# A change to a kernel

A Trainium2 kernel in raw Bass. Each change is traced through the code before it is run; then its result is given, and at the end why.

## The inputs

From the reference program:

~~~python
kernel_name = 'mk_hybrid_d1_jaxref_r8_55ced4'
~~~

The reference program's inputs, by name, type and shape:

~~~text
L0_attn_a_x: float32 [8, 256, 256]
L0_attn_a_nu_log: float32 [32]
L0_attn_a_theta_log: float32 [32]
L0_attn_a_B_re: float32 [32, 256]
L0_attn_a_B_im: float32 [32, 256]
L0_attn_a_C_re: float32 [256, 32]
L0_attn_a_C_im: float32 [256, 32]
L0_attn_a_D: float32 [256]
L0_attn_b_Wq: float32 [256, 256]
L0_attn_b_bq: float32 [256]
L0_attn_b_Wk: float32 [256, 256]
L0_attn_b_bk: float32 [256]
L0_attn_b_Wv: float32 [256, 256]
L0_attn_b_bv: float32 [256]
L0_attn_b_Wo: float32 [256, 256]
L0_attn_b_bo: float32 [256]
L0_ffn_W_up: float32 [1024, 256]
L0_ffn_W_gate: float32 [1024, 256]
L0_ffn_W_down: float32 [256, 1024]
~~~

## The kernel

This version passes the check below. Parts that the changes do not touch are left out, as marked.

~~~python
import concourse.bass as bass
from concourse import mybir
from contextlib import ExitStack
def hybrid_block_kernel(nc, x, nu, theta, b_re, b_im, c_re, c_im, dvec,
                        wq, bq, wk, bk, wv, bv, wo, bo, w_up, w_gate, w_down, out):
    F32, F16, BF16, I32 = mybir.dt.float32, mybir.dt.float16, mybir.dt.bfloat16, mybir.dt.int32
    ALU, ACT, AX = mybir.AluOpType, mybir.ActivationFunctionType, mybir.AxisListType
    P = 128
    B, T, D = x.shape
    TT = T // P
    KD = D // P
    FE = w_up.shape[1]
    NE = FE // P
    H = 16
    HD = D // H
    HT = P // HD
    NST = b_re.shape[1]
    HG = 4
    NG = H // HG
# ... lines 20 to 32 left out
    with ctx:
        def sb(name, shape, dt):
            return ctx.enter_context(nc.sbuf_tensor(name, shape, dt))
        def sem(name):
            return ctx.enter_context(nc.semaphore(name))
# ... lines 38 to 48 left out
        bo_b = sb("bo_b", [P, D], F32)
        d_b = sb("d_b", [P, D], F32)
        bu_w = sb("bu_w", [P, KD, 2, 4 * NST], F32)
        c_w = sb("c_w", [P, D], F32)
# ... lines 53 to 58 left out
        rot_in = sb("rot_in", [P, 2, T], F32)
# ... lines 60 to 74 left out
        turn = sb("turn", [P, 3, T], F32)
        sin_t = sb("sin_t", [P, T], F32)
        cos_t = sb("cos_t", [P, T], F32)
# ... lines 78 to 83 stand in the diff
        xd = sb("xd", [P, TT, D], F32)
        h = [sb(f"h{n}", [P, TT, D], F32) for n in range(4)]
        stats = sb("stats", [P, 4, TT, 6], F32)
        mv = sb("mv", [P, 4, TT, 2], F32)
        vs = sb("vs", [P, 4, TT], F32)
        rstd = sb("rstd", [P, 4, TT], F32)
        hT = {n: sb(f"h{n}T", [P, KD, T], F32) for n in (0, 2)}
        hT_hi = {n: sb(f"h{n}T_hi", [P, KD, T], F16) for n in (1, 3)}
        hT_lo = {n: sb(f"h{n}T_lo", [P, KD, T], F16) for n in (1, 3)}
        rec = sb("rec", [P, 4, T], F32)
        rec_o = sb("rec_o", [P, T], F32)
# ... lines 95 to 97 left out
        hid_hi = sb("hid_hi", [P, NE, T], F16)
        hid_lo = sb("hid_lo", [P, NE, T], F16)
# ... lines 100 to 104 left out
        v_s = sb("v_s", [P, TT, H, 2 * HD], F32)
        nmax = sb("nmax", [P, TT, H], F32)
        nmax_r = sb("nmax_r", [P, TT, H], F32)
        nmax_p = sb("nmax_p", [P, TT, 3, H], BF16)
# ... lines 109 to 111 left out
        rsum = sb("rsum", [P, TT, H], F32)
        o = sb("o", [P, TT, D], F32)
        oT = sb("oT", [P, KD, T], F32)
        scratch = nc.dram_tensor("qk_parts", (3, 2 * KD, P, T), BF16, kind="Internal").ap()
        ffn_ps = [ctx.enter_context(nc.psum_tensor(f"ffn_ps{n}", [P, 2, T], F32)) for n in range(3)]
# ... lines 117 to 123 stand in the diff
        s_const = sem("constants_ready")
        s_abs = sem("weight_abs_sums")
        s_tot = sem("weight_totals")
# ... lines 127 to 137 left out
        s_x = sem("x_in")
        s_st0 = [sem(f"stats{n}_ready") for n in range(4)]
        s_mv = [sem(f"moments{n}_ready") for n in range(4)]
# ... lines 141 to 144 left out
        s_hi = [sem(f"norm{n}T_copied") for n in range(4)]
        s_lo = {n: sem(f"norm{n}T_low_ready") for n in (1, 3)}
# ... lines 147 to 149 left out
        s_rot = sem("inputs_rotated")
        s_rec = sem("recurrence_steps")
        s_y = sem("recurrence_out_done")
        s_x1 = sem("x1_ready")
        s_ug = [sem(f"up_gate{f}_done") for f in range(2)]
        s_th = [sem(f"tanh{f}_done") for f in range(2)]
        s_up1 = [sem(f"gated_up{f}_ready") for f in range(2)]
        s_hid = [sem(f"hidden{f}_ready") for f in range(2)]
        s_hhi = [sem(f"hidden{f}_high_ready") for f in range(2)]
        s_hlo = [sem(f"hidden{f}_low_ready") for f in range(2)]
        s_dn = [sem(f"down{f}_done") for f in range(2)]
        s_res = [sem(f"ffn{f}_residual_ready") for f in range(2)]
        s_qk = sem("qk_done")
        s_v = sem("v_done")
        s_vr = sem("v_ready")
        s_qkb = sem("biased_qk_ready")
# ... lines 166 to 169 left out
        s_max = sem("max_done")
# ... lines 171 to 174 left out
        s_lt = sem("logits_t_done")
        s_exp = sem("exp_done")
        s_msk = sem("masked")
        s_pv = sem("pv_done")
        s_uc = sem("heads_copied")
        s_ut = sem("heads_turned")
        s_rs = sem("row_sums_inverted")
# ... lines 182 to 187 stand in the diff
        s_out = sem("out_written")
        N2 = 2 * NG
        small = [
            (d_b[:, :], dvec.partition_broadcast(P)),
            (c_w[0:NST, :], c_re), (c_w[NST:2 * NST, :], c_im),
            (c_w[2 * NST:3 * NST, :], c_im), (c_w[3 * NST:4 * NST, :], c_re),
            (bq_c[:, :], bq), (bk_c[:, :], bk),
            (bv_b[:, :], bv.partition_broadcast(P)), (bo_b[:, :], bo.partition_broadcast(P)),
# ... lines 196 to 200 left out
        for half in range(2):
            for m, src in enumerate((b_re, b_im, b_im, b_re)):
                c0 = 2 * NST * half + NST * (m % 2)
                small.insert(0, (bu_w[:, :, m // 2, c0:c0 + NST], src.rearrange("(k p) n -> p k n", p=P)))
        def settled(eng):
            eng.nop(nofuse=True)
        block = ctx.enter_context(nc.Block())
        @block.sync
        def _(sp):
            x_v = x.rearrange("b (t p) d -> b p t d", p=P)
            o_v = out.rearrange("b (t p) d -> b p t d", p=P)
            sp.dma_start(nu_c[:, :], nu).then_inc(s_nu, 16)
            sp.dma_start(th_c[:, :], theta).then_inc(s_nu, 16)
            sp.dma_start(xin[:, :, :], x_v[0]).then_inc(s_x, 16)
            for dst, src in small[:13]:
                sp.dma_start(dst, src).then_inc(s_w, 16)
            for m, w in enumerate((w_up, w_gate, w_down)):
                sp.dma_start(w_f[m][:, :].rearrange("p (k e) -> p k e", e=w.shape[1]),
                             w.rearrange("(k p) e -> p k e", p=P)).then_inc(s_wf[m], 16)
            for dst, src in small[13:]:
                sp.dma_start(dst, src).then_inc(s_w, 16)
            def load_x(q):
# ... lines 223 to 232 stand in the diff
                        sp.dma_start(stack[c * HD:(c + 1) * HD].rearrange("i (k g) t -> i k (g t)", k=KD),
                                     scratch[part, base:base + KD].rearrange("k (i g) t -> i k (g t)", g=HT)
                                     ).then_inc(s_st, 16)
            def max_rows(q):
                sp.wait_ge(s_ms, q + 1)
                for a in range(3):
                    sp.dma_start(q_st[CR + a:CR + a + 1], nmax_t[a * H:(a + 1) * H]).then_inc(s_mr, 16)
# ... lines 240 to 263 stand in the diff
            n = [0]
            def link(ins):
# ... lines 266 to 275 left out
            def norm_rstd(n_, q):
                pool.wait_ge(s_mv[n_], q + 1)
                settled(pool)
                g.tensor_scalar(vs[:, n_], mv[:, n_, :, 1], LN_EPS, NORM_SCALE[n_] ** -2,
                                ALU.add, ALU.mult).then_inc(s_vs[n_], 1)
                pool.wait_ge(s_vs[n_], q + 1)
                g.tensor_tensor(rstd[:, n_], vs[:, n_], expo[:, 0:1].to_broadcast([P, TT]),
                                ALU.pow).then_inc(s_rstd[n_], 1)
            def skip(q):
                pool.wait_ge(s_h[0], q + 1)
                for t in range(TT):
                    g.tensor_tensor(xd[:, t], h[0][:, t], d_b[:, :], ALU.mult).then_inc(s_dh, 1)
                for t in range(TT):
                    pool.wait_ge(s_dh, q * TT + t + 1)
                    g.tensor_tensor(xd[:, t], xd[:, t], xin[:, t], ALU.add).then_inc(s_xd, 1)
            def hidden_low(f, q, u):
# ... lines 292 to 303 stand in the diff
                for m, blocks in enumerate((v[:, 0:HG * T].rearrange("p (h q) -> p h q", h=HG)[:, :, 0:P],
                                            v[:, HG * T:SLOT].rearrange("p (h q) -> p h q", h=HG))):
                    pool.wait_ge(s_exp, q * N2 + 2 * k + m + 1)
                    settled(pool)
                    g.affine_select(out=blocks, in_=blocks, compare_op=ALU.is_ge, fill=0.0, base=0,
                                    pattern=[[0, HG], [1, P]], channel_multiplier=-1).then_inc(s_msk, 1)
            norm_rstd(0, 0)
# ... lines 311 to 320 left out
            skip(0)
            g.memset(v_s[:, :, :, :], 1.0)
            g.memset(k_st[:, :, :], 1.0).then_inc(s_const, 1)
# ... lines 324 to 357 stand in the diff
        def _(act):
            a = nc.scalar
            def copy_hT(n, q):
                act.wait_ge(s_tr[n], q + 1)
                dst = hT[n] if n in hT else hT_hi[n]
                a.copy(dst[:, :, :], side[n][:, :].rearrange("p (k t) -> p k t", k=KD)).then_inc(s_hi[n], 1)
            def tanh(f, q, e):
                act.wait_ge(s_ug[f], q * NE + e + 1)
                if e >= 3:
                    act.wait_ge(s_up1[f], q * NE + e - 2)
                a.activation(th[:, e % 3], ffn_ps[e % 3][:, 0], ACT.Tanh, scale=k_tanh[:, 0:1]).then_inc(s_th[f], 1)
# ... lines 369 to 375 stand in the diff
                        high(f, q, e // 2 - 1)
                if es[-1] == NE - 1:
                    high(f, q, NE // 2 - 1)
            def split_qk(q):
# ... lines 380 to 386 left out
                ins.then_inc(s_qkb, 1)
                act.wait_ge(s_qkb, q + 1)
                a.copy(parts[:, 0], qk[:, :, :]).then_inc(s_p0, 1)
            def part1(q):
                act.wait_ge(s_r1, q + 1)
                a.copy(parts[:, 1], qk_r[:, :, :]).then_inc(s_p1, 1)
            def max_turned(q):
                act.wait_ge(s_mt, q + 1)
                a.copy(nmax_t[:, :], att_side[0:3 * H, 0:P].bitcast(BF16)).then_inc(s_ms, 1)
            def exp(q, k):
                if k >= 2:
                    act.wait_ge(s_pv, q * NG + k - 1)
                for m, (c0, c1, src) in enumerate((
                        (0, HG * T, att_ps[:, 0:2, :].rearrange("p a b -> p (a b)")),
                        (HG * T, SLOT, att_ps[:, 2, :]))):
                    act.wait_ge(s_lt, q * N2 + 2 * k + m + 1)
                    a.activation(pexp[:, k % 2, c0:c1], src, ACT.Exp).then_inc(s_exp, 1)
            def copy_heads(q, half):
                act.wait_ge(s_pv, q * NG + 2 * half + 2)
                a.copy(uT[:, half], att_side[:, :]).then_inc(s_uc, 1)
            def copy_oT(q):
                act.wait_ge(s_ot, q + 1)
                a.copy(oT[:, :, :], att_ps[:, 2, :].rearrange("p (k t) -> p k t", k=KD)).then_inc(s_oT, 1)
# ... lines 410 to 417 left out
            copy_hT(0, 0)
# ... lines 419 to 423 left out
            act.wait_ge(s_w, 16 * len(small))
            a.activation(bq4[:, :], bq_c[:, :], ACT.Copy, scale=HD ** -0.5).then_inc(s_bq, 1)
# ... lines 426 to 472 stand in the diff
            n = [0]
            def link(ins):
# ... lines 475 to 477 left out
            def moments(m, q, src):
                for t in range(TT):
                    ins = v.bn_stats(stats[:, m, t], src[:, t])
                ins.then_inc(s_st0[m], 1)
                dve.wait_ge(s_st0[m], q + 1)
                settled(dve)
                for t in range(TT):
                    ins = v.bn_aggr(mv[:, m, t], stats[:, m, t])
                ins.then_inc(s_mv[m], 1)
            def normalise(m, q, src):
                dve.wait_ge(s_rstd[m], q + 1)
                for t in range(TT):
                    ins = v.tensor_scalar(h[m][:, t], src[:, t], mv[:, m, t, 0:1], rstd[:, m, t:t + 1],
                                          ALU.subtract, ALU.mult)
                ins.then_inc(s_h[m], 1)
            def low(m, q):
                dve.wait_ge(s_hi[m], q + 1)
                v.tensor_tensor(hT_lo[m][:, :, :], side[m][:, :].rearrange("p (k t) -> p k t", k=KD),
# ... lines 496 to 503 stand in the diff
                v.tensor_tensor_scan(rec[:, 3], decay[:, :], rec[:, 2], 0.0, ALU.mult, ALU.add).then_inc(s_rec, 1)
                dve.wait_ge(s_rec, q * 2 + 1)
                v.tensor_tensor(rec_o[:, :], rec[:, 3], rot_out[:, :], ALU.mult).then_inc(s_rec, 1)
# ... lines 507 to 513 stand in the diff
                for e in es:
                    dve.wait_ge(s_th[f], q * NE + e + 1)
                    if e >= 4 and e % 2 == 0:
                        dve.wait_ge(s_hlo[f], q * (NE // 2) + e // 2 - 1)
                    v.scalar_tensor_tensor(up1[:, e % 2], th[:, e % 3], 1.0, ffn_ps[e % 3][:, 0],
                                           ALU.add, ALU.mult).then_inc(s_up1[f], 1)
                    dve.wait_ge(s_up1[f], q * NE + e + 1)
                    v.scalar_tensor_tensor(hid[:, (e // 2) % 2, e % 2], up1[:, e % 2], KHID, ffn_ps[e % 3][:, 1],
                                           ALU.mult, ALU.mult).then_inc(s_hid[f], 1)
            def ffn_residual(f, q, src, dst):
                dve.wait_ge(s_dn[f], q + 1)
                v.scalar_tensor_tensor(dst[:, :, :].rearrange("p t d -> p (t d)"), ffn_side[:, :], k_down[:, 1:2],
                                       src[:, :, :].rearrange("p t d -> p (t d)"),
                                       ALU.mult, ALU.add).then_inc(s_res[f], 1)
            def take_v(q):
                dve.wait_ge(s_v, q + 1)
                for t in range(TT):
                    ins = v.tensor_tensor(v_s[:, t, :, 0:HD],
                                          att_ps[:, 2, t * D:(t + 1) * D].rearrange("p (h d) -> p h d", h=H),
                                          bv_b[:, :].rearrange("p (h d) -> p h d", h=H), ALU.add)
                ins.then_inc(s_vr, 1)
            def rest1(q):
                dve.wait_ge(s_p0, q + 1)
                v.tensor_tensor(qk_r[:, :, :], qk[:, :, :], parts[:, 0], ALU.subtract).then_inc(s_r1, 1)
            def part2(q):
                dve.wait_ge(s_p1, q + 1)
                v.tensor_tensor(parts[:, 2], qk_r[:, :, :], parts[:, 1], ALU.subtract).then_inc(s_p2, 1)
            def row_max(q, g):
                hs = slice(g * HG, (g + 1) * HG)
                dve.wait_ge(s_s, q * N2 + 2 * g + 1)
                v.tensor_reduce(nmax[:, 1, hs], att_ps[:, 0:2, :].rearrange("p a (h k) -> p (a h) k", k=T), AX.X,
                                ALU.max, negate=True).then_inc(s_max, 1)
                dve.wait_ge(s_s, q * N2 + 2 * g + 2)
                v.tensor_reduce(nmax[:, 0, hs], att_ps[:, 2, :].rearrange("p (h k) -> p h k", k=P), AX.X,
                                ALU.max, negate=True).then_inc(s_max, 1)
            def max_parts(q):
                dve.wait_ge(s_max, q * N2 + N2)
# ... lines 551 to 557 left out
            def normalise_heads(q, half):
# ... lines 559 to 567 left out
            def residual3(q):
                dve.wait_ge(s_wo, q + 1)
                dve.wait_ge(s_xbo, q + 1)
                v.tensor_tensor(x3[:, :, :].rearrange("p t d -> p (t d)"), att_side[:, :],
                                x2b[:, :, :].rearrange("p t d -> p (t d)"), ALU.add).then_inc(s_x3, 1)
                dve.wait_ge(s_x3, q + 1)
# ... lines 574 to 577 left out
            v.tensor_scalar(col[:, 2:3], col[:, 0:1], -1.0, -1.0, ALU.mult, ALU.add).then_inc(s_mag, 1)
# ... lines 579 to 593 left out
            dve.wait_ge(s_x, 16)
# ... lines 595 to 597 left out
            v.tensor_scalar(col[:, 4:5], col[:, 11:12], 1.0, 0.0, ALU.add, ALU.max).then_inc(s_omg, 1)
# ... lines 599 to 607 left out
            def quantise(m, q):
# ... lines 609 to 611 left out
                v.tensor_scalar(whalf[:, 0, m:m + 1], wscale[:, m:m + 1], 0.5, None, ALU.mult)
                link(v.tensor_scalar(whalf[:, 1, m:m + 1], wscale[:, m:m + 1], -0.5, None, ALU.mult))
# ... lines 614 to 618 left out
            recurrence(0)
            residual1(0)
            moments(1, 0, x1)
            quantise(0, wu_q)
            quantise(1, wg_q)
            v.tensor_scalar(k_tanh[:, :], wscale[:, 0:1], 0.5 / UP, None, ALU.mult).then_inc(s_tab, 1)
            link(v.tensor_scalar(k_down[:, 0:1], wscale[:, 0:1], wscale[:, 1:2], 2.0, ALU.mult, ALU.mult))
            normalise(1, 0, x1)
            low(1, 0)
            hidden(0, 0, range(2))
            quantise(2, wd_q)
# ... lines 630 to 686 stand in the diff
            t_ = nc.tensor
            def transpose_norm(m, q):
                pe.wait_ge(s_h[m], q + 1)
                for t in range(TT):
                    for c in range(KD):
                        ins = t_.transpose(side[m][:, c * T + t * P:c * T + (t + 1) * P],
                                           h[m][:, t, c * P:(c + 1) * P], ident[:, :])
                ins.then_inc(s_tr[m], 1)
            def input_maps(q):
# ... lines 696 to 708 stand in the diff
                m = 2 * f + 1
                if es[0] == 0:
                    pe.wait_ge(s_hi[m], q + 1)
                    pe.wait_ge(s_lo[m], q + 1)
                for e in es:
                    if e >= 3:
                        pe.wait_ge(s_hid[f], q * NE + e - 2)
                    for j, w in enumerate((wu_q, wg_q)):
                        for c in range(KD):
                            for part, src in enumerate((hT_hi[m], hT_lo[m])):
                                ins = t_.matmul(ffn_ps[e % 3][:, j], w[:, c, e * P:(e + 1) * P], src[:, c],
                                                start=(c == 0 and part == 0), stop=(c == KD - 1 and part == 1))
                    ins.then_inc(s_ug[f], 1)
            def down(f, q, t):
                if t == 0:
                    pe.wait_ge(s_hlo[f], q * (NE // 2) + NE // 2)
                for e in range(NE):
                    for part, src in enumerate((hid_hi, hid_lo)):
                        ins = t_.matmul(ffn_side[:, t * D:(t + 1) * D], src[:, e, t * P:(t + 1) * P], wd_q[:, e],
# ... lines 728 to 734 stand in the diff
                        for c in range(KD):
# ... lines 736 to 741 stand in the diff
                                        wv_s[:, c], start=(c == 0), stop=(c == KD - 1))
                ins.then_inc(s_v, 1)
            def scores(q, g):
                if g == 0:
                    pe.wait_ge(s_st, q * 192 + 192)
                    pe.wait_ge(s_vr, q + 1)
                else:
                    pe.wait_ge(s_max, q * N2 + 2 * g - 1)
                m2 = causal[:, :].unsqueeze(1).to_broadcast([P, 2, P])
                for j in range(HG // 2):
                    t_.matmul(att_ps[:, j, :].rearrange("p (h k) -> p h k", h=2)[:, :, P:T], ident_b[:, :], m2,
                              start=True, stop=False, skip_group_check=True)
                    for hh in range(2):
                        hd = g * HG + 2 * j + hh
                        ins = t_.matmul(att_ps[:, j, hh * T:(hh + 1) * T], q_st[0:CR, hd, P:T], k_st[0:CR, hd],
                                        start=False, stop=(hh == 1), skip_group_check=True)
                ins.then_inc(s_s, 1)
                if g:
                    pe.wait_ge(s_max, q * N2 + 2 * g)
# ... lines 761 to 768 left out
            def turn_max(q):
                pe.wait_ge(s_mp, q * 4 + 4)
                settled(pe)
                for t in range(TT):
                    ins = t_.transpose(att_side[0:3 * H, t * P // 2:(t + 1) * P // 2].bitcast(BF16),
                                       nmax_p[:, t].rearrange("p a h -> p (a h)"), ident_b[:, :])
                ins.then_inc(s_mt, 1)
            def logits_t(q, g):
                if g == 0:
                    pe.wait_ge(s_mr, q * 48 + 48)
                    pe.wait_ge(s_max, q * N2 + N2)
                else:
                    pe.wait_ge(s_exp, q * N2 + 2 * g - 1)
# ... lines 782 to 785 left out
                ins.then_inc(s_lt, 1)
                if g:
                    pe.wait_ge(s_exp, q * N2 + 2 * g)
# ... lines 789 to 792 left out
                ins.then_inc(s_lt, 1)
            def weigh_v(q, g):
                pe.wait_ge(s_msk, q * N2 + 2 * g + 2)
# ... lines 796 to 806 left out
                ins.then_inc(s_pv, 1)
            def turn_heads(q, half):
                pe.wait_ge(s_uc, q * 2 + half + 1)
                pe.wait_ge(s_exp, q * N2 + N2)
# ... lines 811 to 816 left out
            def turn_back(q):
                pe.wait_ge(s_on, q * 2 + 2)
                for t in range(TT):
                    for c in range(KD):
                        ins = t_.transpose(att_ps[:, 2, c * T + t * P:c * T + (t + 1) * P],
                                           o[:, t, c * P:(c + 1) * P], ident[:, :])
                ins.then_inc(s_ot, 1)
            def project_out(q):
                pe.wait_ge(s_oT, q + 1)
                for t in range(TT):
                    for c in range(KD):
                        ins = t_.matmul(att_side[:, t * D:(t + 1) * D], oT[:, c, t * P:(t + 1) * P], wo_s[:, c],
                                        start=(c == 0), stop=(c == KD - 1))
                ins.then_inc(s_wo, 1)
# ... lines 831 to 833 left out
            input_maps(0)
            pe.wait_ge(s_const, 2)
            for m in range(3):
                pe.wait_ge(s_abs, m + 1)
                t_.matmul(ffn_ps[m][:, 0, 0:1], ones[:, :], wsum[:, m:m + 1], start=True, stop=True).then_inc(s_tot, 1)
            output_map(0)
            transpose_norm(1, 0)
            pe.wait_ge(s_quant, 2)
            up_gate(0, 0, range(2))
            pe.wait_ge(s_quant, 3)
            up_gate(0, 0, range(2, NE))
# ... lines 845 to 915 stand in the diff
            down(1, B - 1, 1)
def kernel(**inputs):
# ... lines 918 to 943 left out
~~~

## The check

Each version is built for the chip and then run in the instruction-level simulator with its race detector on. The run must end, and the outputs must be finite and agree with the reference within bounds. A version can fail by a data race, a semaphore race, a deadlock, NaN or inf, wrong values, a read of memory that it has not written, or a refusal by the build. The simulator fills memory that was never written with NaN and refuses most reads of bytes that still belong to an earlier tile.

## Change 1, to the kernel above

~~~diff
--- before.py
+++ after.py
@@ -78,6 +78,7 @@
         xin = sb("xin", [P, TT, D], F32)
         x1 = sb("x1", [P, TT, D], F32)
         x2 = sb("x2", [P, TT, D], F32)
+        x2_held = sb("x2_held", [P, TT, D], F32)
         x2b = sb("x2b", [P, TT, D], F32)
         x3 = sb("x3", [P, TT, D], F32)
         x4 = sb("x4", [P, TT, D], F32)
@@ -117,7 +118,7 @@
         att_ps = ctx.enter_context(nc.psum_tensor("att_ps", [P, 3, 512], F32))
         att_side = ctx.enter_context(nc.psum_tensor("att_side", [P, 512], F32))
         ffn_side = ctx.enter_context(nc.psum_tensor("ffn_side", [P, 512], F32))
-        side = [ffn_side, ffn_side, att_side, ffn_side]
+        side = [att_side, ffn_side, att_side, ffn_side]
         s_nu = sem("nu_theta_in")
         s_w = sem("weights_in")
         s_wf = [sem(f"ffn_weight{m}_in") for m in range(3)]
@@ -182,6 +183,7 @@
         s_on = sem("heads_normalised")
         s_ot = sem("attention_turned_back")
         s_oT = sem("attention_ready")
+        s_x2h = sem("x2_copied")
         s_xbo = sem("bias_added")
         s_wo = sem("wo_done")
         s_x3 = sem("x3_ready")
@@ -223,10 +225,11 @@
                 sp.wait_ge(s_xd, q * TT)
                 sp.wait_ge(s_h[0], q)
                 sp.dma_start(xin[:, :, :], x_v[q]).then_inc(s_x, 16)
-            def stacks(q):
+            def write_parts(q):
                 sp.wait_ge(s_p2, q + 1)
                 sp.dma_start(scratch.rearrange("a k p t -> p (a k) t"),
                              parts[:, :, :, :].rearrange("p a k t -> p (a k) t")).then_inc(s_sw, 16)
+            def stacks(q):
                 sp.wait_ge(s_sw, q * 16 + 16)
                 for c in range(6):
                     for stack, part, base in ((q_st, Q_PART[c], 0), (k_st, K_PART[c], KD)):
@@ -240,24 +243,32 @@
             def store(q):
                 sp.wait_ge(s_res[1], q + 1)
                 sp.dma_start(o_v[q], x4[:, :, :]).then_inc(s_out, 16)
-                sp.wait_ge(s_out, q * 16 + 16)
-                settled(sp)
+            def trip(b, att=True, qkv=True, load=True, ffn=True):
+                if load:
+                    load_x(b + 3)
+                if att:
+                    max_rows(b)
+                if qkv:
+                    write_parts(b + 1)
+                if ffn:
+                    store(b - 1)
+                if qkv:
+                    if att:
+                        sp.wait_ge(s_lt, b * N2 + N2)
+                        settled(sp)
+                    if ffn:
+                        sp.wait_ge(s_out, b * 16)
+                    settled(sp)
+                    stacks(b + 1)
             load_x(1)
-            stacks(0)
-            load_x(2)
-            max_rows(0)
-            with nc.sync.Fori(1, B - 2) as b:
-                stacks(b)
-                store(b - 1)
-                load_x(b + 2)
-                max_rows(b)
-            stacks(B - 2)
-            store(B - 3)
-            max_rows(B - 2)
-            stacks(B - 1)
-            store(B - 2)
-            max_rows(B - 1)
+            trip(-1, att=False, ffn=False)
+            trip(0, ffn=False)
+            with nc.sync.Fori(1, B - 3) as b:
+                trip(b)
+            for b in range(B - 3, B):
+                trip(b, load=False, qkv=b + 1 < B)
             store(B - 1)
+            sp.wait_ge(s_out, B * 16)
         @block.gpsimd
         def _(pool):
             g = nc.gpsimd
@@ -292,12 +303,18 @@
                 pool.wait_ge(s_hhi[f], q * (NE // 2) + u + 1)
                 g.tensor_tensor(hid_lo[:, 2 * u:2 * u + 2], hid[:, u % 2], hid_hi[:, 2 * u:2 * u + 2],
                                 ALU.subtract).then_inc(s_hlo[f], 1)
+            def hold(q):
+                pool.wait_ge(s_res[0], q + 1)
+                if not isinstance(q, int) or q > 0:
+                    pool.wait_ge(s_xbo, q)
+                settled(pool)
+                g.tensor_copy(x2_held[:, :, :], x2[:, :, :]).then_inc(s_x2h, 1)
             def add_bias(q, first):
-                pool.wait_ge(s_res[0], q + 1)
+                pool.wait_ge(s_x2h, q + 1)
                 if not first:
                     pool.wait_ge(s_x3, q)
                 for t in range(TT):
-                    ins = g.tensor_tensor(x2b[:, t], x2[:, t], bo_b[:, :], ALU.add)
+                    ins = g.tensor_tensor(x2b[:, t], x2_held[:, t], bo_b[:, :], ALU.add)
                 ins.then_inc(s_xbo, 1)
             def mask(q, k):
                 v = pexp[:, k % 2]
@@ -324,34 +341,46 @@
             norm_rstd(1, 0)
             for u in range(NE // 2):
                 hidden_low(0, 0, u)
-            norm_rstd(2, 0)
-            def trip(b, first=False, last=False):
-                if not last:
-                    norm_rstd(0, b + 1)
-                    skip(b + 1)
-                add_bias(b, first)
-                if not first:
-                    for u in range(NE // 2):
-                        hidden_low(1, b - 1, u)
-                if not last:
-                    norm_rstd(1, b + 1)
-                    hidden_low(0, b + 1, 0)
-                    hidden_low(0, b + 1, 1)
-                mask(b, 0)
-                mask(b, 1)
-                if not last:
-                    hidden_low(0, b + 1, 2)
-                mask(b, 2)
-                if not last:
-                    hidden_low(0, b + 1, 3)
-                mask(b, 3)
-                if not last:
+            def trip(b, att=True, qkv=True, rec=True, ffn=True):
+                if ffn:
+                    norm_rstd(3, b - 1)
+                if rec:
+                    norm_rstd(0, b + 2)
+                if qkv:
                     norm_rstd(2, b + 1)
-                norm_rstd(3, b)
-            trip(0, first=True)
-            with nc.gpsimd.Fori(1, B - 1) as b:
+                if rec:
+                    skip(b + 2)
+                if att:
+                    add_bias(b, first=not ffn)
+                if ffn:
+                    hidden_low(1, b - 1, 0)
+                if qkv:
+                    hold(b + 1)
+                if ffn:
+                    hidden_low(1, b - 1, 1)
+                if rec:
+                    norm_rstd(1, b + 2)
+                if ffn:
+                    hidden_low(1, b - 1, 2)
+                    hidden_low(1, b - 1, 3)
+                if att:
+                    mask(b, 0)
+                    mask(b, 1)
+                    mask(b, 2)
+                if rec:
+                    hidden_low(0, b + 2, 0)
+                if att:
+                    mask(b, 3)
+                if rec:
+                    for u in range(1, NE // 2):
+                        hidden_low(0, b + 2, u)
+            trip(-1, att=False, ffn=False)
+            trip(0, ffn=False)
+            with nc.gpsimd.Fori(1, B - 2) as b:
                 trip(b)
-            trip(B - 1, last=True)
+            trip(B - 2, rec=False)
+            trip(B - 1, rec=False, qkv=False)
+            norm_rstd(3, B - 1)
             for u in range(NE // 2):
                 hidden_low(1, B - 1, u)
         @block.scalar
@@ -369,7 +398,7 @@
             def high(f, q, u):
                 act.wait_ge(s_hid[f], q * NE + 2 * u + 2)
                 a.copy(hid_hi[:, 2 * u:2 * u + 2], hid[:, u % 2]).then_inc(s_hhi[f], 1)
-            def ffn(f, q, es):
+            def swiglu(f, q, es):
                 for e in es:
                     tanh(f, q, e)
                     if e % 2 == 1 and e >= 3:
@@ -426,47 +455,58 @@
             act.wait_ge(s_bq, 1)
             copy_hT(1, 0)
             act.wait_ge(s_tab, 1)
-            ffn(0, 0, range(NE))
-            def trip(b, first=False, last=False):
-                copy_hT(2, b)
-                split_qk(b)
-                if not first:
+            swiglu(0, 0, range(NE))
+            def trip(b, att=True, qkv=True, rec=True, ffn=True):
+                if rec:
+                    copy_hT(0, b + 2)
+                if ffn:
                     copy_hT(3, b - 1)
-                part1(b)
-                if not first:
-                    act.wait_ge(s_dn[0], b + 1)
-                    ffn(1, b - 1, (0, 1, 2))
-                if not last:
-                    copy_hT(0, b + 1)
-                if not first:
-                    ffn(1, b - 1, range(3, NE))
-                if not last:
-                    copy_hT(1, b + 1)
-                    if not first:
+                    swiglu(1, b - 1, range(5))
+                if qkv:
+                    copy_hT(2, b + 1)
+                if ffn:
+                    swiglu(1, b - 1, (5,))
+                if rec:
+                    copy_hT(1, b + 2)
+                if att:
+                    max_turned(b)
+                if ffn:
+                    swiglu(1, b - 1, (6, 7))
+                if qkv:
+                    split_qk(b + 1)
+                if att:
+                    exp(b, 0)
+                if qkv:
+                    part1(b + 1)
+                if att:
+                    exp(b, 1)
+                if rec:
+                    if ffn:
                         act.wait_ge(s_dn[1], b)
-                    ffn(0, b + 1, (0, 1))
-                max_turned(b)
-                if not last:
-                    ffn(0, b + 1, (2, 3, 4))
-                exp(b, 0)
-                if not last:
-                    ffn(0, b + 1, (5,))
-                exp(b, 1)
-                if not last:
-                    ffn(0, b + 1, (6,))
-                exp(b, 2)
-                copy_heads(b, 0)
-                if not last:
-                    ffn(0, b + 1, (7,))
-                exp(b, 3)
-                copy_heads(b, 1)
-                copy_oT(b)
-            trip(0, first=True)
-            with nc.scalar.Fori(1, B - 1) as b:
+                    swiglu(0, b + 2, (0,))
+                if att:
+                    exp(b, 2)
+                    copy_heads(b, 0)
+                if rec:
+                    swiglu(0, b + 2, (1,))
+                if att:
+                    exp(b, 3)
+                if rec:
+                    swiglu(0, b + 2, (2,))
+                if att:
+                    copy_heads(b, 1)
+                if rec:
+                    swiglu(0, b + 2, range(3, NE))
+                if att:
+                    copy_oT(b)
+            trip(-1, att=False, ffn=False)
+            trip(0, ffn=False)
+            with nc.scalar.Fori(1, B - 2) as b:
                 trip(b)
-            trip(B - 1, last=True)
+            trip(B - 2, rec=False)
+            trip(B - 1, rec=False, qkv=False)
             copy_hT(3, B - 1)
-            ffn(1, B - 1, range(NE))
+            swiglu(1, B - 1, range(NE))
         @block.vector
         def _(dve):
             v = nc.vector
@@ -496,8 +536,8 @@
                                 hT_hi[m][:, :, :], ALU.subtract).then_inc(s_lo[m], 1)
             def recurrence(q):
                 dve.wait_ge(s_bu, q + 1)
-                v.tensor_tensor(rec[:, 0], ffn_side[:, 0:T], rot_in[:, 0], ALU.mult)
-                v.tensor_tensor(rec[:, 1], ffn_side[:, T:2 * T], rot_in[:, 1], ALU.mult).then_inc(s_rot, 1)
+                v.tensor_tensor(rec[:, 0], att_side[:, 0:T], rot_in[:, 0], ALU.mult)
+                v.tensor_tensor(rec[:, 1], att_side[:, T:2 * T], rot_in[:, 1], ALU.mult).then_inc(s_rot, 1)
                 dve.wait_ge(s_rot, q * 2 + 1)
                 v.tensor_tensor(rec[:, 2], rec[:, 0], rec[:, 1], ALU.add).then_inc(s_rot, 1)
                 dve.wait_ge(s_rot, q * 2 + 2)
@@ -507,7 +547,7 @@
             def residual1(q):
                 dve.wait_ge(s_xd, q * TT + TT)
                 dve.wait_ge(s_y, q + 1)
-                v.tensor_tensor(x1[:, :, :].rearrange("p t d -> p (t d)"), ffn_side[:, :],
+                v.tensor_tensor(x1[:, :, :].rearrange("p t d -> p (t d)"), att_side[:, :],
                                 xd[:, :, :].rearrange("p t d -> p (t d)"), ALU.add).then_inc(s_x1, 1)
                 dve.wait_ge(s_x1, q + 1)
             def hidden(f, q, es):
@@ -630,57 +670,89 @@
             link(v.tensor_scalar(k_down[:, 1:2], k_down[:, 0:1], wscale[:, 2:3], None, ALU.mult))
             hidden(0, 0, range(2, NE))
             ffn_residual(0, 0, x1, x2)
-            dve.wait_ge(s_res[0], 1)
-            moments(2, 0, x2)
-            normalise(2, 0, x2)
-            def trip(b, first=False, last=False):
-                if not last:
-                    dve.wait_ge(s_x, b * 16 + 32)
-                    moments(0, b + 1, xin)
-                    normalise(0, b + 1, xin)
-                rest1(b)
-                take_v(b)
-                part2(b)
-                if not first:
-                    low(3, b - 1)
-                    hidden(1, b - 1, range(4))
-                if not last:
-                    recurrence(b + 1)
-                if not first:
-                    hidden(1, b - 1, range(4, NE))
-                row_max(b, 0)
-                row_max(b, 1)
-                if not first:
-                    ffn_residual(1, b - 1, x3, x4)
-                row_max(b, 2)
-                if not last:
-                    residual1(b + 1)
-                    moments(1, b + 1, x1)
-                row_max(b, 3)
-                if not last:
-                    normalise(1, b + 1, x1)
-                max_parts(b)
-                if not last:
-                    low(1, b + 1)
-                    hidden(0, b + 1, range(NE))
-                normalise_heads(b, 0)
-                if not last:
-                    dve.wait_ge(s_xbo, b + 1)
-                    ffn_residual(0, b + 1, x1, x2)
+            def trip(b, att=True, qkv=True, rec=True, ffn=True):
+                if ffn:
+                    moments(3, b - 1, x3)
+                if rec:
+                    dve.wait_ge(s_x, b * 16 + 48)
+                    moments(0, b + 2, xin)
+                if ffn:
+                    normalise(3, b - 1, x3)
+                if qkv:
                     dve.wait_ge(s_res[0], b + 2)
                     moments(2, b + 1, x2)
-                normalise_heads(b, 1)
-                if not last:
+                if rec:
+                    normalise(0, b + 2, xin)
+                if qkv:
                     normalise(2, b + 1, x2)
-                residual3(b)
-                moments(3, b, x3)
-                normalise(3, b, x3)
-            trip(0, first=True)
-            with nc.vector.Fori(1, B - 1) as b:
+                if ffn:
+                    low(3, b - 1)
+                if rec:
+                    recurrence(b + 2)
+                if ffn:
+                    hidden(1, b - 1, (0, 1))
+                if att:
+                    row_max(b, 0)
+                if ffn:
+                    hidden(1, b - 1, (2,))
+                if att:
+                    row_max(b, 1)
+                if ffn:
+                    hidden(1, b - 1, (3,))
+                if rec:
+                    residual1(b + 2)
+                    moments(1, b + 2, x1)
+                if att:
+                    row_max(b, 2)
+                if rec:
+                    normalise(1, b + 2, x1)
+                if ffn:
+                    hidden(1, b - 1, (4,))
+                if att:
+                    row_max(b, 3)
+                    max_parts(b)
+                if ffn:
+                    hidden(1, b - 1, (5,))
+                if rec:
+                    low(1, b + 2)
+                if ffn:
+                    hidden(1, b - 1, (6, 7))
+                if qkv:
+                    rest1(b + 1)
+                if ffn:
+                    ffn_residual(1, b - 1, x3, x4)
+                if qkv:
+                    part2(b + 1)
+                if rec:
+                    hidden(0, b + 2, (0, 1, 2))
+                if att:
+                    normalise_heads(b, 0)
+                if qkv:
+                    if att:
+                        dve.wait_ge(s_pv, b * NG + NG)
+                    take_v(b + 1)
+                if rec:
+                    hidden(0, b + 2, (3, 4))
+                if att:
+                    normalise_heads(b, 1)
+                if rec:
+                    hidden(0, b + 2, (5, 6, 7))
+                if att:
+                    residual3(b)
+                if rec:
+                    dve.wait_ge(s_x2h, b + 2)
+                    ffn_residual(0, b + 2, x1, x2)
+            trip(-1, att=False, ffn=False)
+            trip(0, ffn=False)
+            with nc.vector.Fori(1, B - 2) as b:
                 trip(b)
-            trip(B - 1, last=True)
+            trip(B - 2, rec=False)
+            trip(B - 1, rec=False, qkv=False)
+            moments(3, B - 1, x3)
+            normalise(3, B - 1, x3)
             low(3, B - 1)
             hidden(1, B - 1, range(NE))
+            dve.wait_ge(s_out, (B - 1) * 16)
             ffn_residual(1, B - 1, x3, x4)
         @block.tensor
         def _(pe):
@@ -696,13 +768,13 @@
                 pe.wait_ge(s_hi[0], q + 1)
                 for m in range(2):
                     for c in range(KD):
-                        ins = t_.matmul(ffn_side[:, m * T:(m + 1) * T], bu_w[:, c, m], hT[0][:, c],
+                        ins = t_.matmul(att_side[:, m * T:(m + 1) * T], bu_w[:, c, m], hT[0][:, c],
                                         start=(c == 0), stop=(c == KD - 1))
                 ins.then_inc(s_bu, 1)
             def output_map(q):
                 pe.wait_ge(s_rec, q * 2 + 2)
                 for t in range(TT):
-                    ins = t_.matmul(ffn_side[:, t * D:(t + 1) * D], rec_o[:, t * P:(t + 1) * P], c_w[:, :],
+                    ins = t_.matmul(att_side[:, t * D:(t + 1) * D], rec_o[:, t * P:(t + 1) * P], c_w[:, :],
                                     start=True, stop=True)
                 ins.then_inc(s_y, 1)
             def up_gate(f, q, es):
@@ -728,7 +800,7 @@
                                         start=(e == 0 and part == 0), stop=(e == NE - 1 and part == 1))
                 if t == TT - 1:
                     ins.then_inc(s_dn[f], 1)
-            def project(q):
+            def project_qk(q):
                 pe.wait_ge(s_hi[2], q + 1)
                 for m, w in ((0, wq_s), (1, wk_s)):
                     for t in range(KD):
@@ -736,6 +808,7 @@
                             ins = t_.matmul(att_ps[:, m, t * T:(t + 1) * T], w[:, c, t * P:(t + 1) * P],
                                             hT[2][:, c], start=(c == 0), stop=(c == KD - 1))
                 ins.then_inc(s_qk, 1)
+            def project_v(q):
                 for t in range(TT):
                     for c in range(KD):
                         ins = t_.matmul(att_ps[:, 2, t * D:(t + 1) * D], hT[2][:, c, t * P:(t + 1) * P],
@@ -845,71 +918,121 @@
             down(0, 0, 0)
             down(0, 0, 1)
             pe.wait_ge(s_const, 3)
-            def trip(b, first=False, last=False):
-                if not first:
-                    pe.wait_ge(s_x3, b)
-                transpose_norm(2, b)
-                project(b)
-                if not first:
-                    pe.wait_ge(s_res[0], b + 1)
+            def trip(b, att=True, qkv=True, rec=True, ffn=True):
+                if rec:
+                    if ffn:
+                        pe.wait_ge(s_x3, b)
+                    transpose_norm(0, b + 2)
+                if ffn:
+                    if qkv:
+                        pe.wait_ge(s_res[0], b + 2)
+                    else:
+                        pe.wait_ge(s_res[1], b - 1)
                     transpose_norm(3, b - 1)
-                    up_gate(1, b - 1, (0, 1, 2))
-                if not last:
-                    if first:
-                        pe.wait_ge(s_res[0], b + 1)
-                    transpose_norm(0, b + 1)
-                if not first:
-                    up_gate(1, b - 1, (3, 4))
-                if not last:
-                    input_maps(b + 1)
-                if not first:
-                    up_gate(1, b - 1, (5, 6, 7))
-                scores(b, 0)
-                if not first:
-                    if not last:
-                        pe.wait_ge(s_rot, b * 2 + 3)
+                if rec:
+                    input_maps(b + 2)
+                if ffn:
+                    up_gate(1, b - 1, (0, 1))
+                if att:
+                    scores(b, 0)
+                if ffn:
+                    up_gate(1, b - 1, (2,))
+                if att:
+                    scores(b, 1)
+                if rec:
+                    output_map(b + 2)
+                if ffn:
+                    up_gate(1, b - 1, (3,))
+                if att:
+                    scores(b, 2)
+                if ffn:
+                    up_gate(1, b - 1, (4,))
+                if qkv:
+                    if rec:
+                        pe.wait_ge(s_x1, b + 3)
+                    else:
+                        pe.wait_ge(s_x3, b)
+                    transpose_norm(2, b + 1)
+                if att:
+                    scores(b, 3)
+                if ffn:
+                    up_gate(1, b - 1, (5,))
+                if rec:
+                    if not ffn:
+                        pe.wait_ge(s_res[0], b + 2)
+                    transpose_norm(1, b + 2)
+                if att:
+                    if qkv:
+                        pe.wait_ge(s_hi[2], b + 2)
+                    else:
+                        pe.wait_ge(s_x3, b)
+                    turn_max(b)
+                if ffn:
+                    up_gate(1, b - 1, (6, 7))
+                if qkv:
+                    if att:
+                        pe.wait_ge(s_max, b * N2 + N2)
+                    project_qk(b + 1)
+                if ffn:
+                    if rec:
+                        pe.wait_ge(s_hi[1], b + 3)
+                        pe.wait_ge(s_lo[1], b + 3)
                     down(1, b - 1, 0)
-                scores(b, 1)
-                if not first:
+                if att:
+                    if qkv:
+                        pe.wait_ge(s_qkb, b + 2)
+                    logits_t(b, 0)
+                if ffn:
                     down(1, b - 1, 1)
-                scores(b, 2)
-                if not last:
-                    if not first:
+                if att:
+                    logits_t(b, 1)
+                    weigh_v(b, 0)
+                if rec:
+                    up_gate(0, b + 2, (0,))
+                if att:
+                    logits_t(b, 2)
+                    weigh_v(b, 1)
+                if rec:
+                    up_gate(0, b + 2, (1,))
+                if att:
+                    logits_t(b, 3)
+                    weigh_v(b, 2)
+                if rec:
+                    up_gate(0, b + 2, (2,))
+                if att:
+                    weigh_v(b, 3)
+                if rec:
+                    up_gate(0, b + 2, (3,))
+                if att:
+                    turn_heads(b, 0)
+                if qkv:
+                    project_v(b + 1)
+                if rec:
+                    up_gate(0, b + 2, (4,))
+                if att:
+                    turn_heads(b, 1)
+                if rec:
+                    up_gate(0, b + 2, (5,))
+                if att:
+                    if qkv:
+                        pe.wait_ge(s_vr, b + 2)
+                    turn_back(b)
+                if rec:
+                    up_gate(0, b + 2, (6, 7))
+                if att:
+                    project_out(b)
+                if rec:
+                    if ffn:
                         pe.wait_ge(s_res[1], b)
-                    output_map(b + 1)
-                scores(b, 3)
-                if not last:
-                    transpose_norm(1, b + 1)
-                    up_gate(0, b + 1, (0, 1))
-                turn_max(b)
-                if not last:
-                    up_gate(0, b + 1, (2, 3, 4))
-                logits_t(b, 0)
-                if not last:
-                    up_gate(0, b + 1, (5,))
-                logits_t(b, 1)
-                weigh_v(b, 0)
-                if not last:
-                    up_gate(0, b + 1, (6,))
-                logits_t(b, 2)
-                weigh_v(b, 1)
-                if not last:
-                    up_gate(0, b + 1, (7,))
-                logits_t(b, 3)
-                weigh_v(b, 2)
-                if not last:
-                    down(0, b + 1, 0)
-                weigh_v(b, 3)
-                turn_heads(b, 0)
-                if not last:
-                    down(0, b + 1, 1)
-                turn_heads(b, 1)
-                turn_back(b)
-                project_out(b)
-            trip(0, first=True)
-            with nc.tensor.Fori(1, B - 1) as b:
+                    down(0, b + 2, 0)
+                    down(0, b + 2, 1)
+            trip(-1, att=False, ffn=False)
+            trip(0, ffn=False)
+            with nc.tensor.Fori(1, B - 2) as b:
                 trip(b)
-            trip(B - 1, last=True)
+            trip(B - 2, rec=False)
+            trip(B - 1, rec=False, qkv=False)
+            pe.wait_ge(s_res[1], B - 1)
             transpose_norm(3, B - 1)
             up_gate(1, B - 1, range(NE))
             down(1, B - 1, 0)
~~~

### Trace

1. Hunks in order.
- SBUF adds `x2_held` ([P, TT, D] F32).
- `side[0]` moves from `ffn_side` to `att_side`.
- New semaphore `s_x2h`.
- SP: `stacks` splits into `write_parts` and `stacks`; a new `trip` loads b+3, stores b-1 and stages parts b+1.
- Pool: `hold(q)` copies x2 to `x2_held`, which `add_bias` now reads; new trip order, with the recurrence side two items ahead.
- ACT: `ffn` becomes `swiglu`; new order.
- DVE: `recurrence` and `residual1` read `att_side`; new order; waits on `s_x2h`, `s_pv`, `s_out`.
- PE: `input_maps` and `output_map` write `att_side`; `project` splits into `project_qk` and `project_v`; new order and waits.
- All five engines run trips -1 and 0, a loop, then tail trips.

2. Does `hold` protect x2 and `x2_held`? Trip -1: Pool runs `hold(0)` after `s_res[0]` >= 1 and increments `s_x2h` to 1. DVE ends its trip -1 with `dve.wait_ge(s_x2h, b + 2)`, that is 1, before `ffn_residual(0, 1, x1, x2)` overwrites x2. In trip 0 `add_bias(0)` needs `s_x2h` >= 1, and `hold(1)` waits `s_xbo` >= 1, so `x2_held` is not overwritten under the reader. The operands are SBUF on Pool, which is legal. Closed.

3. Is `att_side` free for `transpose_norm(0, b + 2)`? In a middle trip `pe.wait_ge(s_x3, b)` says residual3 of b-1 has read it. In trip 0 that wait is absent; the last use there was `transpose_norm(2, 0)`, and `project_qk(0)` waited on `s_hi[2]` >= 1. Within a trip, `transpose_norm(2, b + 1)` follows `pe.wait_ge(s_x1, b + 3)`, so residual1 has finished, and `turn_max` follows `s_hi[2]` >= b+2. These close.

4. Is `ffn_side` free for norm 1 and `down`? `transpose_norm(1, b + 2)` follows up_gate(1), which waited `s_hi[3]` and `s_lo[3]`. `down(1, b - 1, 0)` comes after explicit waits on `s_hi[1]` and `s_lo[1]`. Trip -1 and trip 0 wait `s_res[0]` >= b+2. Nothing is left open there.

5. `att_ps`: `project_qk(b + 1)` follows `s_max` >= b*N2+N2, so the scores are read. `logits_t(b, 0)` follows `s_qkb` >= b+2. `turn_back` reuses bank 2 after `s_vr` >= b+2. `take_v(b + 1)` overwrites `v_s` only after `s_pv` >= b*NG+NG. The bank that `turn_heads` writes stands in left-out lines and is not judged.

6. SP: x4 of b-2 must be stored before `ffn_residual(1, b - 1)`. Trip b-1 waits `s_out` >= (b-1)*16 before `stacks(b)`; scores(b) wait `s_st`, and DVE has taken row_max(b) before writing x4. The final write has its own `s_out` wait. `stacks(b + 1)` overwrites q_st and k_st only after `s_lt` >= b*N2+N2. Ordered.

7. Trip -1 run by hand. Pool: norm_rstd(0,1), norm_rstd(2,0), skip(1), hold(0), norm_rstd(1,1), then hidden_low(0, 1, 0..3). There is no mask in this trip. ACT: copies, split_qk(0), part1(0), then swiglu(0, 1, 0..2) and 3..7. PE reaches `project_v(0)` after up_gate e=3, which needs one hidden; DVE does hidden 0..2 before `take_v(0)`. The trip drains, and `s_hhi[0]` stands at 8 (four highs each for q=0 and q=1, with NE = 8 as the tuples up to 7 cover).

8. Trip 0 has att, qkv and rec true. Pool's end of trip reads: mask(0,0), mask(0,1), mask(0,2), then `hidden_low(0, b + 2, 0)`, then `mask(b, 3)`. Question: can that hidden_low proceed before mask 3? It executes `pool.wait_ge(s_hhi[f], q * (NE // 2) + u + 1)` with q=2, u=0, so it needs `s_hhi[0]` >= 9. The ninth increment is `high(0, 2, 0)` on ACT.

9. When does ACT issue `high(0, 2, 0)`? Within `swiglu`, `if e % 2 == 1 and e >= 3:` leads to `high(f, q, e // 2 - 1)`; e=3 gives u=0. Calls with (0,), (1,) and (2,) issue no high: e=1 is odd but below 3, and `es[-1] == NE - 1` is false. The e=3 call is in `swiglu(0, b + 2, range(3, NE))`, which stands after `copy_heads(b, 1)`.

10. `copy_heads(0, 1)` runs `act.wait_ge(s_pv, q * NG + 2 * half + 2)`, so `s_pv` >= 4. `s_pv` rises by one per `weigh_v`, and DVE's own `b * NG + NG` agrees. The fourth is `weigh_v(0, 3)`, which waits `pe.wait_ge(s_msk, q * N2 + 2 * g + 2)`, that is 8. Each mask gives two increments, so masks 0 to 2 give 6, and 8 requires `mask(0, 3)`.

11. The cycle: Pool's mask(0,3) sits behind hidden_low(0,2,0); that waits for ACT's high(0,2,0); that sits behind copy_heads(0,1); that waits for PE's weigh_v(0,3); that waits for mask(0,3). Can any queue overtake? Each engine's stream waits in place. The Trainium skill, on PSUM, calls the ScalarE, VectorE and GpSimdE queues strict FIFO, and lets TensorE only pull weight loads ahead. Nothing breaks the cycle.

12. Is this point really reached? ACT before it: exp(0,0) needs logits 0; swiglu(0,2,(0,)) needs up_gate e=0, which PE issues after weigh_v(0,0), needing mask 0; exp(0,2) needs `s_pv` >= 1; swiglu e=1 follows weigh_v(0,1); exp(0,3) needs logits 3, which waits exp of group 2; swiglu e=2 follows weigh_v(0,2) and mask 2. All are satisfiable, so ACT arrives at copy_heads(0,1) and stops. PE stops at weigh_v(0,3), DVE soon after in hidden(0, 2, ...) or normalise_heads, then at `s_pv` >= 4 before `take_v(1)`. SP keeps waiting for later work.

13. The other places: with ffn true the same order recurs, so later trips would not escape. `x2_held` is small, and its space total cannot be formed from the printed lines. No unordered access was found in trips -1 and 0 ahead of the stall.

14. Weighing: the four-engine wait cycle in trip 0 holds on every schedule, since it depends on program order and counts alone. No race, NaN or refusal was found ahead of it. The forecast is a deadlock, first met at `copy_heads(0, 1)`, `weigh_v(0, 3)` and `hidden_low(0, 2, 0)`.

Verdict before the run: it deadlocks (chance of passing: 3 in 100).

### Result

The version deadlocked.

~~~text
DeadlockException: Deadlock detected!
simulate(): machine quiescent with 45 timeline(s) still parked — deadlock:
  core 0 I-136: parked on SemWait { wait: SyncWait { sync_type: semaphore, id: 150, ant_name: Some("skip_ready"), wait_mode: sem_ge_reg, wait_value: None, wait_reg: Some("SP_tmp_133") }, receive_overhead_ns: 0 }
  core 0 I-1463: parked on SemWait { wait: SyncWait { sync_type: semaphore, id: 194, ant_name: Some("heads_turned"), wait_mode: sem_ge_imm, wait_value: Some(1), wait_reg: None }, receive_overhead_ns: 7 }
  core 0 I-2488: parked on SemWait { wait: SyncWait { sync_type: semaphore, id: 191, ant_name: Some("masked"), wait_mode: sem_ge_imm, wait_value: Some(8), wait_reg: None }, receive_overhead_ns: 29 }
[cut]
~~~

## Trying a fix

Step 11 found this cycle. In the message, "masked" >= 8 is `weigh_v(0, 3)`, and "heads_turned" >= 1 is likely DVE's left-out wait in `normalise_heads(0, 0)`. "skip_ready" is SP waiting in `load_x`. The rest is cut. `mask(b, 3)` has to precede `hidden_low(0, b + 2, 0)`.

~~~diff
--- before.py
+++ after.py
@@ -368,10 +368,7 @@
                     mask(b, 1)
                     mask(b, 2)
-                if rec:
-                    hidden_low(0, b + 2, 0)
-                if att:
                     mask(b, 3)
                 if rec:
-                    for u in range(1, NE // 2):
+                    for u in range(NE // 2):
                         hidden_low(0, b + 2, u)
             trip(-1, att=False, ffn=False)
~~~

`mask(b, 3)` then needs only the exponentials of group 3, which ACT issues before `copy_heads(b, 1)`. DVE first needs `hidden_low(0, b + 2, 0)` at e=4, and ACT supplies its high part at e=3. Counts and space are unchanged. Left-out lines, or a race in the middle trips that the stall hid, remain the risk; the printed orders show none, so a pass is likelier. Chance of passing: 84 in 100.

The patched version passed the check.

The pass confirms that the cycle is gone and that no second fault lay behind it in the simulator; the patched version was not run on a chip. The patch cures the fault and adds no excess order. It gives up no overlap, since that wait could never end ahead of `mask(b, 3)`. "has to precede" holds for the printed ACT and PE orders; changing both would also do. The "heads_turned" reading guessed at left-out lines. No other printed place needs mending.

## Why change 1 failed

An in-order engine must not wait for an increment that itself depends on work queued behind the wait; the code's program order and counts decide this. Before the change ACT ran `ffn(0, b + 1, (7,))` ahead of `exp(b, 3)`, and PE ran that item's last `up_gate` ahead of `weigh_v(b, 2)`, so Pool's interleaved `hidden_low` needed no later mask. A chip would hang too (not run).

The trace in hindsight. The forecast was right, by the right cause. Steps 8 to 11 decided it, and the message confirms the count of 8 in step 10.

Step 13 is false of the last two trips, B - 2 and B - 1: with `rec=False` they run no `hidden_low(0, b + 2, ...)`, so the order recurs only in the trips of the loop. Step 14 is false in "four-engine": the cycle of step 11 runs through three engines, Pool, ACT and PE, and DVE and SP only starve behind it.

Step 12 leaves DVE's stopping place open. `hidden(0, 2, (0, 1, 2))` can finish, because ACT issues e=2 before `copy_heads(0, 1)`, so `normalise_heads(0, 0)` is the likely place; its wait is in left-out lines. The pass of the patched version settles what step 5 left open, for the simulator's run only.

To carry over. When work for a later item is interleaved between steps of the current one on several in-order engines, trace each wait that is new or has moved, or whose increment has moved, to the exact call that makes the increment, and check that neither that call nor anything ahead of it needs work behind the wait.
